# A change to a kernel

A Trainium2 kernel in Tile for eight cores. Each change is traced through the code before it is run; then its result is given, and at the end why.

## The inputs

From the reference program:

~~~python
kernel_name = 'mk_seq_preln_d1_jaxref_r4_cc7249'
~~~

The reference program's inputs, by name, type and shape, before any split over the cores:

~~~text
L0_attn_x: bfloat16 [16, 512, 256]
L0_attn_Wq: bfloat16 [256, 256]
L0_attn_bq: bfloat16 [256]
L0_attn_Wk: bfloat16 [256, 256]
L0_attn_bk: bfloat16 [256]
L0_attn_Wv: bfloat16 [256, 256]
L0_attn_bv: bfloat16 [256]
L0_attn_Wo: bfloat16 [256, 256]
L0_ffn_router_w: bfloat16 [8, 256]
L0_ffn_router_b: bfloat16 [8]
L0_ffn_temperature: bfloat16 [1]
L0_ffn_wg: bfloat16 [8, 256, 512]
L0_ffn_wp: bfloat16 [8, 256, 512]
L0_ffn_wo: bfloat16 [8, 512, 256]
~~~

## The kernel

This version passes the check below.

~~~python
from concourse import mybir
from concourse.masks import make_identity
FP = mybir.dt.float32
BF = mybir.dt.bfloat16
U32 = mybir.dt.uint32
A = mybir.ActivationFunctionType
O = mybir.AluOpType
X = mybir.AxisListType.X
CAP = 192
def input_shard_spec():
    return {"L0_attn_x": (("core_a", "core_b", "hbm"), None, None)}
def kernel(tc, ins, outs):
    nc = tc.nc
    v, s, g_, pe = nc.vector, nc.scalar, nc.gpsimd, nc.tensor
    x = ins["L0_attn_x"]
    out = outs[0]
    ALL = [list(range(8))]
    with tc.sbuf_pool(name="const", bufs=1) as cp, tc.sbuf_pool(name="work", bufs=2) as wp_, \
            tc.psum_pool(name="pm", bufs=2) as pm:
        xs = cp.tile([128, 8, 256], BF, name="xs")
        wn = {}
        for nm in ("k", "q"):
            wn[nm] = cp.tile([128, 2, 256], BF, name="wn" + nm)
        def ldx(b):
            nc.sync.dma_start(out=xs[:, 4 * b:4 * b + 4, :], in_=x[b].rearrange("(c p) e -> p c e", p=128))
        ldx(0)
        for nm in ("k", "q"):
            s.dma_start(out=wn[nm][:], in_=ins["L0_attn_W" + nm][:, :].rearrange("(c p) e -> p c e", p=128))
        wv_n = cp.tile([128, 2, 256], BF, name="wvn")
        s.dma_start(out=wv_n[:], in_=ins["L0_attn_Wv"][:, :].rearrange("(c p) e -> p c e", p=128))
        bqk = {}
        for nm in ("q", "k"):
            t = cp.tile([128, 4], BF, name=f"b{nm}")
            g_.memset(t[:], 0.0)
            src = ins["L0_attn_b" + nm][:].rearrange("(g i d) -> i d g", g=4, i=4)
            for i in range(4):
                nc.sync.dma_start(out=t[32 * i:32 * i + 16, :], in_=src[i])
            bqk[nm] = t
        bv = cp.tile([128, 256], BF, name="bv")
        s.dma_start(out=bv[:], in_=ins["L0_attn_bv"][:].partition_broadcast(128))
        ldx(1)
        wo_n = cp.tile([128, 2, 256], BF, name="won")
        nc.sync.dma_start(out=wo_n[:], in_=ins["L0_attn_Wo"][:, :].rearrange("(c p) e -> p c e", p=128))
        rb = cp.tile([128, 8], BF, name="rb")
        nc.sync.dma_start(out=rb[:], in_=ins["L0_ffn_router_b"][:].partition_broadcast(128))
        tmp = cp.tile([128, 1], BF, name="tmp")
        nc.sync.dma_start(out=tmp[:], in_=ins["L0_ffn_temperature"][:].partition_broadcast(128))
        rw_n = cp.tile([8, 256], BF, name="rwn")
        nc.sync.dma_start(out=rw_n[:], in_=ins["L0_ffn_router_w"][:, :])
        xrT = []
        for b in range(2):
            t = cp.tile([128, 2, 512], BF, name=f"xrT{b}")
            nc.sync.dma_start_transpose(out=t[:], in_=x[b])
            xrT.append(t)
        wg = cp.tile([128, 8, 2, 512], BF, name="wg")
        wpp = cp.tile([128, 8, 2, 512], BF, name="wpp")
        wo = cp.tile([128, 8, 4, 256], BF, name="wo")
        for e in range(8):
            nc.sync.dma_start(out=wg[:, e], in_=ins["L0_ffn_wg"][e].rearrange("(c p) f -> p c f", p=128))
            nc.sync.dma_start(out=wpp[:, e], in_=ins["L0_ffn_wp"][e].rearrange("(c p) f -> p c f", p=128))
            nc.sync.dma_start(out=wo[:, e], in_=ins["L0_ffn_wo"][e].rearrange("(c p) f -> p c f", p=128))
        ident = cp.tile([128, 128], BF, name="ident")
        make_identity(nc, ident[:])
        halfc = cp.tile([128, 4], FP, name="halfc")
        g_.memset(halfc[:], -0.5)
        ind = cp.tile([128, 4], FP, name="ind")
        sel4 = ident[:].rearrange("p (a b) -> p a b", a=4)
        for r in (16, 17, 18):
            v.tensor_reduce(ind[:, r - 16:r - 15], sel4[:, :, r], X, O.add)
        augq = cp.tile([128, 512], BF, name="augq")
        augk = cp.tile([128, 512], BF, name="augk")
        g_.memset(augq[:], 0.0)
        g_.memset(augk[:], 0.0)
        v.tensor_copy(augq[:, 0:1], ind[:, 0:1])
        v.tensor_copy(augq[:, 511:512], ind[:, 1:2])
        v.tensor_scalar(augk[:], augk[:], ind[:, 2:3], None, O.add)
        v.tensor_scalar(augk[:, 511:512], ind[:, 0:1], -4.0e9, ind[:, 2:3], O.mult, O.add)
        v.tensor_scalar(augk[:, 0:1], ind[:, 1:2], -4.0e9, ind[:, 2:3], O.mult, O.add)
        aug = {"q": augq, "k": augk}
        bqkf = {}
        for nm in ("q", "k"):
            t = cp.tile([128, 4], FP, name=f"bf{nm}")
            g_.tensor_copy(t[:], bqk[nm][:])
            bqkf[nm] = t
        identf = cp.tile([128, 128], FP, name="identf")
        g_.tensor_copy(identf[:], ident[:])
        ones = cp.tile([128, 128], FP, name="ones")
        g_.memset(ones[:], 1.0)
        onesb = cp.tile([128, 128], BF, name="onesb")
        g_.memset(onesb[:], 1.0)
        io8i = cp.tile([128, 8], mybir.dt.int32, name="io8i")
        g_.iota(io8i[:], pattern=[[1, 8]], base=0, channel_multiplier=0)
        io8 = cp.tile([128, 8], FP, name="io8")
        g_.tensor_copy(io8[:], io8i[:])
        triu = cp.tile([128, 128], BF, name="triu")
        g_.memset(triu[:], 1.0)
        g_.affine_select(out=triu[:], in_=triu[:], pattern=[[1, 128]], base=0, channel_multiplier=-1, compare_op=O.is_gt, fill=0.0)
        ioci = cp.tile([128, CAP], mybir.dt.int32, name="ioci")
        g_.iota(ioci[:], pattern=[[1, CAP]], base=0, channel_multiplier=0)
        ioc = cp.tile([128, CAP], BF, name="ioc")
        g_.tensor_copy(ioc[:], ioci[:])
        invT = cp.tile([128, 1], FP, name="invT")
        sumrw = cp.tile([128, 8], FP, name="sumrw")
        rwT = cp.tile([128, 2, 8], BF, name="rwT")
        woT = cp.tile([128, 2, 272], BF, name="woT")
        wvT = cp.tile([128, 2, 256], BF, name="wvT")
        wT = {}
        for nm in ("k", "q"):
            wT[nm] = cp.tile([128, 2, 16, 32], BF, name="wT" + nm)
            g_.memset(wT[nm][:], 0.0)
        def mm(shape, dt=FP, nm="mm"):
            return pm.tile(list(shape), dt, name=nm, tag="mm")
        def prep_qk(nm, eng):
            pt = mm([128, 2, 256], BF)
            for c in range(2):
                for f in range(2):
                    pe.transpose(pt[:, c, 128 * f:128 * f + 128], wn[nm][:, f, 128 * c:128 * c + 128], ident[:])
            src = pt[:].rearrange("p c (h d) -> p c h d", h=16)
            (s.copy if eng is s else v.tensor_copy)(wT[nm][:, :, :, 0:16], src)
        def prep_v():
            pt = mm([128, 2, 256], BF)
            for c in range(2):
                for f in range(2):
                    pe.transpose(pt[:, c, 128 * f:128 * f + 128], wv_n[:, f, 128 * c:128 * c + 128], ident[:])
            s.copy(wvT[:], pt[:])
        def prep_o():
            pt = mm([128, 2, 256], BF)
            for c in range(2):
                for f in range(2):
                    pe.transpose(pt[:, c, 128 * f:128 * f + 128], wo_n[:, f, 128 * c:128 * c + 128], ident[:])
            v.tensor_copy(woT[:, :, 0:256], pt[:])
            ptr = mm([128, 2, 8], BF)
            for c in range(2):
                pe.transpose(ptr[:, c, :], rw_n[:, 128 * c:128 * c + 128], ident[0:8, 0:8])
            v.tensor_copy(rwT[:], ptr[:])
        def prep_r():
            pM = mm([128, 3, 8])
            for c in range(2):
                for f in range(2):
                    pe.matmul(pM[:, c, :], wo_n[:, f, 128 * c:128 * c + 128], rwT[:, f, :], start=f == 0, stop=f == 1)
            for f in range(2):
                pe.matmul(pM[:, 2, :], onesb[:], rwT[:, f, :], start=f == 0, stop=f == 1)
            mh = wp_.tile([128, 2, 8], FP, name="mh")
            v.tensor_copy(woT[:, :, 256:264], pM[:, 0:2, :])
            v.tensor_copy(mh[:], woT[:, :, 256:264])
            v.tensor_tensor(woT[:, :, 264:272], pM[:, 0:2, :], mh[:], O.subtract)
            v.tensor_copy(sumrw[:], pM[:, 2, :])
            v.tensor_scalar(invT[:], tmp[:], 0.1, None, O.max)
            v.reciprocal(invT[:], invT[:])
        def lnstats(src):
            st = wp_.tile([128, 4, 6], FP, name="st")
            mv = wp_.tile([128, 4, 2], FP, name="mv")
            rs = wp_.tile([128, 4], FP, name="rs")
            for c in range(4):
                v.bn_stats(st[:, c, :], src[:, c, :])
                v.bn_aggr(mv[:, c, :], st[:, c, :])
            g_.tensor_scalar(rs[:], mv[:, :, 1], 1e-5, None, O.add)
            g_.tensor_tensor(rs[:], rs[:], halfc[:], O.pow)
            return mv, rs
        def lnapply(src, dst, mv, rs, eng):
            for c in range(4):
                eng.tensor_scalar(dst[:, c, :], src[:, c, :], mv[:, c, 0:1], rs[:, c:c + 1], O.subtract, O.mult)
        def tr_tok(src, dst, copy):
            pt = mm([128, 2, 512], BF)
            for e in range(2):
                for c in range(4):
                    pe.transpose(pt[:, e, 128 * c:128 * c + 128], src[:, c, 128 * e:128 * e + 128], ident[:])
            copy(dst[:], pt[:])
        ap_cm = tc.sbuf_pool(name="att", bufs=1)
        ap_ = ap_cm.__enter__()
        qT, kT, vA, xT1 = [], [], [], []
        for b in range(2):
            qT.append(ap_.tile([128, 4, 512], BF, name=f"qt{b}"))
            kT.append(ap_.tile([128, 4, 512], BF, name=f"kt{b}"))
            va = ap_.tile([128, 4, 16, 17], BF, name=f"va{b}")
            g_.memset(va[:, :, :, 16:17], 1.0)
            vA.append(va)
            xT1.append(ap_.tile([128, 2, 512], BF, name=f"xT{b}"))
        def ln1(b, eng):
            xn = ap_.tile([128, 4, 256], BF, name="xn", bufs=1)
            src = xs[:, 4 * b:4 * b + 4]
            lnapply(src, xn, *lnstats(src), eng)
            return xn
        def qk(b, gi, nm):
            dst = qT[b] if nm == "q" else kT[b]
            ps = mm([128, 512])
            for c in range(2):
                pe.matmul(ps[:], wT[nm][:, c, 4 * gi:4 * gi + 4, :].rearrange("p a b -> p (a b)"), xT1[b][:, c, :], start=c == 0, stop=c == 1)
            v.scalar_tensor_tensor(dst[:, gi, :], ps[:], bqkf[nm][:, gi:gi + 1], aug[nm][:], O.add, O.add)
        def vproj(b, t2):
            ps = mm([128, 2, 256])
            for t in range(2):
                for c in range(2):
                    pe.matmul(ps[:, t, :], xT1[b][:, c, 128 * (2 * t2 + t):128 * (2 * t2 + t) + 128], wvT[:, c, :], start=c == 0, stop=c == 1)
            v.tensor_tensor(vA[b][:, 2 * t2:2 * t2 + 2, :, 0:16], ps[:].rearrange("p t (h d) -> p t h d", h=16),
                            bv[:].rearrange("p (h d) -> p h d", h=16).unsqueeze(1).to_broadcast([128, 2, 16, 16]), O.add)
        mine = [cp.tile([128, 1024], BF, name=f"mine{b}") for b in range(2)]
        rcp = cp.tile([128, 2, 4, 2, 8], FP, name="rcp")
        attk = [cp.tile([128, 4, 256], BF, name=f"attk{b}") for b in range(2)]
        def scores(u):
            b, gi, kc = u
            tiles = []
            for pr in range(2):
                ps = psc.tile([128, 2, 512], FP, name="ps", tag="ps")
                tiles.append(ps)
                for j in range(2):
                    r = 32 * (2 * pr + j)
                    pe.matmul(ps[:, j, :], kT[b][r:r + 32, gi, 128 * kc:128 * kc + 128], qT[b][r:r + 32, gi, :],
                              start=True, stop=True, tile_position=(r, 0))
            return tiles
        def exps(tiles):
            out_ = []
            for ps in tiles:
                p = ap_.tile([128, 2, 512], BF, name="p", bufs=15)
                s.activation(p[:], ps[:], A.Exp, scale=0.25)
                out_.append(p)
            return out_
        def pv(b, gi, pr, pts):
            po = mm([128, 4, 2, 17])
            for j in range(2):
                for t in range(4):
                    for k in range(4):
                        pe.matmul(po[:, t, j, :], pts[k][pr][:, j, 128 * t:128 * t + 128], vA[b][:, k, 4 * gi + 2 * pr + j, :],
                                  start=k == 0, stop=k == 3)
            rc = rcp[:, b, gi, pr, :].rearrange("p (t i) -> p t i", t=4)
            v.reciprocal(rc, po[:, :, :, 16])
            h = 4 * gi + 2 * pr
            v.tensor_tensor(attk[b][:, :, 16 * h:16 * h + 32].rearrange("p t (i d) -> p t i d", i=2), po[:, :, :, 0:16],
                            rc.unsqueeze(3).to_broadcast([128, 4, 2, 16]), O.mult)
        def wt(nm, shape=(128, 4, 8), dt=FP):
            return wp_.tile(list(shape), dt, name=nm)
        def b4(a):
            return a.unsqueeze(2).to_broadcast([128, 4, 8])
        def b8(a):
            return a.unsqueeze(1).to_broadcast([128, 4, 8])
        res = [None, None]
        def after(b, tail):
            ev = s.copy if tail else v.tensor_copy
            st = {}
            def s_att():
                st["aT"] = wp_.tile([128, 2, 512], BF, name="aT", bufs=1)
                tr_tok(attk[b], st["aT"], ev)
                st["x1"] = wp_.tile([128, 4, 256], FP, name="x1")
                st["L"] = wt("L")
            def s_wo(t):
                def go():
                    ps = mm([128, 272])
                    for c in range(2):
                        pe.matmul(ps[:], st["aT"][:, c, 128 * t:128 * t + 128], woT[:, c, :], start=c == 0, stop=False)
                    for c in range(2):
                        pe.matmul(ps[:, 256:264], xrT[b][:, c, 128 * t:128 * t + 128], rwT[:, c, :], start=False, stop=c == 1)
                    v.tensor_tensor(st["x1"][:, t, :], ps[:, 0:256], xs[:, 4 * b + t, :], O.add)
                    v.tensor_reduce(st["L"][:, t, :], ps[:, 256:272].rearrange("p (a e) -> p e a", a=2), X, O.add)
                return go
            def s_ln():
                mv, rs = lnstats(st["x1"])
                st["xn"] = wp_.tile([128, 4, 256], BF, name="xn2")
                L = st["L"]
                t1 = wt("t1")
                v.tensor_tensor(t1[:], b4(mv[:, :, 0]), b8(sumrw[:]), O.mult)
                v.tensor_tensor(L[:], L[:], t1[:], O.subtract)
                v.tensor_tensor(L[:], L[:], b4(rs[:]), O.mult)
                v.tensor_tensor(L[:], L[:], b8(rb[:]), O.add)
                rm = wt("rm", (128, 4))
                v.tensor_reduce(rm[:], L[:], X, O.max)
                v.tensor_tensor(L[:], L[:], b4(rm[:]), O.subtract)
                lnapply(st["x1"], st["xn"], mv, rs, v if tail else g_)
            def s_c1():
                pt = mm([32, 128])
                pe.transpose(pt[:], st["L"][:].rearrange("p a b -> p (a b)"), identf[:])
                st["cm"] = wt("cm", (32, 1))
                v.tensor_reduce(st["cm"][:], pt[:], X, O.max)
            def s_c2():
                pt1 = mm([1, 32])
                pe.transpose(pt1[:], st["cm"][:], identf[0:32, 0:32])
                st["cm1"] = wt("cm1", (1, 8))
                v.tensor_reduce(st["cm1"][:], pt1[:].rearrange("p (a b) -> p b a", a=4), X, O.max)
            def s_c3():
                pcm = mm([128, 8])
                pe.matmul(pcm[:], ones[0:1, :], st["cm1"][:], start=True, stop=True)
                L = st["L"]
                v.tensor_tensor(L[:], L[:], b8(pcm[:]), O.subtract)
                st["K"] = wt("K")
                s.activation(st["K"][:], L[:], A.Exp, scale=invT[:])
                st["r"] = wt("rsk", (128, 4))
                st["c"] = wt("csk", (128, 8))
                st["G"] = wt("G")
            def s_acc():
                st["acc"] = wp_.tile([128, 4, 256], FP, name="acc")
                g_.tensor_tensor(st["acc"][:], st["x1"][:], st["xn"][:], O.add)
            def s_it(it):
                def go():
                    K, r, c, G = st["K"], st["r"], st["c"], st["G"]
                    if it:
                        v.tensor_tensor(G[:], K[:], b8(c[:]), O.mult)
                    v.tensor_reduce(r[:], (G if it else K)[:], X, O.add)
                    v.reciprocal(r[:], r[:])
                    pc = mm([128, 8])
                    for t in range(4):
                        pe.matmul(pc[:], r[:, t:t + 1].to_broadcast([128, 128]), K[:, t, :], start=t == 0, stop=t == 3)
                    v.reciprocal(c[:], pc[:])
                return go
            def s_top():
                K, r, c, G = st["K"], st["r"], st["c"], st["G"]
                v.tensor_tensor(G[:], K[:], b8(c[:]), O.mult)
                v.tensor_tensor(G[:], G[:], b4(r[:]), O.mult)
                m8 = wt("m8")
                ix = wt("ix", dt=U32)
                for t in range(4):
                    v.max(m8[:, t, :], G[:, t, :])
                    v.max_index(ix[:, t, :], m8[:, t, :], G[:, t, :])
                ixf = wt("ixf", (128, 4, 2))
                v.tensor_copy(ixf[:], ix[:, :, 0:2])
                o1 = wt("o1")
                m = wt("m", dt=BF)
                v.tensor_tensor(o1[:], b8(io8[:]), b4(ixf[:, :, 0]), O.is_equal)
                v.tensor_tensor(m[:], b8(io8[:]), b4(ixf[:, :, 1]), O.is_equal)
                v.tensor_tensor(m[:], o1[:], m[:], O.add)
                st["m"] = m
                pr = mm([128, 4, 8])
                pe.matmul(pr[:], triu[:], m[:], start=True, stop=False)
                for d in range(1, 4):
                    pe.matmul(pr[:, d:4, :], onesb[:], m[:, 0:4 - d, :], start=False, stop=d == 3)
                rk = wt("rk")
                v.scalar_tensor_tensor(rk[:], pr[:], 1.0, m[:], O.add, O.mult)
                v.tensor_scalar(rk[:], rk[:], -1.0, None, O.add)
                oh = wp_.tile([128, 4, 8, CAP], BF, name="oh")
                for e in range(8):
                    for t in range(4):
                        v.tensor_scalar(oh[:, t, e, :], ioc[:], rk[:, t, e:e + 1], None, O.is_equal)
                q = wt("q", (128, 4))
                v.tensor_reduce(q[:], G[:], X, O.add)
                v.tensor_scalar(q[:], q[:], 1e-8, 1e-8, O.add, O.mult)
                v.tensor_tensor(q[:], q[:], m8[:, :, 0], O.add)
                v.tensor_tensor(q[:], q[:], m8[:, :, 1], O.add)
                v.reciprocal(q[:], q[:])
                v.tensor_tensor(G[:], G[:], m[:], O.mult)
                gw = wt("gw", dt=BF)
                v.tensor_tensor(gw[:], G[:], b4(q[:]), O.mult)
                res[b] = (st["xn"], st["acc"], gw, oh)
            return [s_att] + [s_wo(t) for t in range(4)] + [s_ln, s_c1, s_c2, s_c3, s_acc] + [s_it(i) for i in range(3)] + [s_top]
        xn = ln1(0, v)
        prep_qk("k", s)
        prep_qk("q", s)
        tr_tok(xn, xT1[0], v.tensor_copy)
        qk(0, 0, "k")
        qk(0, 0, "q")
        units = [(b, gi, kc) for b in range(2) for gi in range(4) for kc in range(4)]
        bg = {}
        def at(n, f):
            bg.setdefault(n, []).append(f)
        at(0, prep_v)
        at(0, lambda: vproj(0, 0))
        at(1, lambda: vproj(0, 1))
        for gi in (1, 2, 3):
            at(4 * gi - 3, lambda gi=gi: qk(0, gi, "k"))
            at(4 * gi - 2, lambda gi=gi: qk(0, gi, "q"))
        xnb = []
        at(0, lambda: xnb.append(ln1(1, g_)))
        at(6, lambda: tr_tok(xnb[0], xT1[1], v.tensor_copy))
        at(7, prep_o)
        at(8, prep_r)
        at(10, lambda: vproj(1, 0))
        at(11, lambda: vproj(1, 1))
        at(11, lambda: qk(1, 0, "k"))
        at(12, lambda: qk(1, 0, "q"))
        for gi in (1, 2, 3):
            at(4 * gi + 9, lambda gi=gi: qk(1, gi, "k"))
            at(4 * gi + 10, lambda gi=gi: qk(1, gi, "q"))
        for n, f in enumerate(after(0, False)):
            at(18 + n, f)
        EN = {mybir.EngineType.PE, mybir.EngineType.Activation}
        psc_cm = tc.psum_pool(name="psc", bufs=3)
        psc = psc_cm.__enter__()
        with tc.manual_schedule(engines=EN):
            pend = scores(units[0])
            pts = {}
            for n, u in enumerate(units):
                nxt = scores(units[n + 1]) if n + 1 < len(units) else None
                pts.setdefault(n // 4, []).append(exps(pend))
                if n >= 4 and n % 4 < 2:
                    m = n // 4 - 1
                    pv(m // 4, m % 4, n % 4, pts[m])
                for f in bg.get(n, []):
                    f()
                pend = nxt
            for pr in range(2):
                pv(1, 3, pr, pts[7])
        psc_cm.__exit__(None, None, None)
        ap_cm.__exit__(None, None, None)
        tp_cm = tc.sbuf_pool(name="tail", bufs=1, reuse_waits="tile")
        tp_ = tp_cm.__enter__()
        every = [tp_.tile([128, 8, 1024], BF, name=f"every{b}") for b in range(2)]
        pt_cm = tc.psum_pool(name="ptl", bufs=6, reuse_waits="tile")
        ptl = pt_cm.__enter__()
        def tm(shape, dt=FP):
            return ptl.tile(list(shape), dt, name="tm", tag="tm")
        def sparse(b, xn, acc, gw, oh):
            ohf = oh[:].rearrange("p t e s -> p t (e s)")
            gsp = mm([128, 12, 2])
            for T in range(12):
                for t in range(4):
                    e0 = 2 * (T // 3)
                    pe.matmul(gsp[:, T, :], ohf[:, t, 128 * T:128 * T + 128], gw[:, t, e0:e0 + 2], start=t == 0, stop=t == 3)
            gs = tp_.tile([128, 12, 2], FP, name="gs")
            v.tensor_copy(gs[:], gsp[:])
            ohT = tp_.tile([128, 12, 512], BF, name="ohT", bufs=1)
            Y = tp_.tile([128, 12, 256], BF, name="Y", bufs=1)
            for ep in range(4):
                H = []
                for e in (2 * ep, 2 * ep + 1):
                    pgt = mm([128, 2, CAP])
                    for d in range(2):
                        for t in range(4):
                            pe.matmul(pgt[:, d, :], xn[:, t, 128 * d:128 * d + 128], oh[:, t, e, :], start=t == 0, stop=t == 3)
                    xg = tp_.tile([128, 2, CAP], BF, name="xg", bufs=3)
                    s.copy(xg[:], pgt[:])
                    h = tp_.tile([128, 4, CAP], BF, name="h", bufs=3)
                    H.append(h)
                    for f2 in range(2):
                        pg = tm([128, 2, CAP])
                        pp = tm([128, 2, CAP])
                        for f in range(2):
                            for w, dst in ((wg, pg), (wpp, pp)):
                                for c in range(2):
                                    pe.matmul(dst[:, f, :], w[:, e, c, 128 * (2 * f2 + f):128 * (2 * f2 + f) + 128], xg[:, c, :], start=c == 0, stop=c == 1)
                        rg = tp_.tile([128, 2, CAP], BF, name="rg", bufs=3)
                        s.activation(rg[:], pg[:], A.Relu)
                        v.tensor_tensor(h[:, 2 * f2:2 * f2 + 2, :], pp[:], rg[:], O.mult)
                for half in range(2):
                    pT = mm([128, 2, 512], BF) if half else mm([128, 512], BF)
                    tiles = (3 * ep + 1, 3 * ep + 2) if half else (3 * ep,)
                    for k, T in enumerate(tiles):
                        for t in range(4):
                            o = pT[:, k, 128 * t:128 * t + 128] if half else pT[:, 128 * t:128 * t + 128]
                            pe.transpose(o, ohf[:, t, 128 * T:128 * T + 128], ident[:])
                    (v.tensor_copy)(ohT[:, tiles[0]:tiles[-1] + 1, :], pT[:] if half else pT[:].unsqueeze(1))
                y0 = tm([128, 256])
                y1 = tm([128, 256])
                y2 = tm([128, 256])
                for f in range(4):
                    pe.matmul(y0[:], H[0][:, f, 0:128], wo[:, 2 * ep, f, :], start=f == 0, stop=f == 3)
                for f in range(4):
                    pe.matmul(y1[0:64, :], H[0][:, f, 128:192], wo[:, 2 * ep, f, :], start=f == 0, stop=f == 3, tile_position=(0, 0))
                    pe.matmul(y1[64:128, :], H[1][:, f, 0:64], wo[:, 2 * ep + 1, f, :], start=f == 0, stop=f == 3, tile_position=(0, 64))
                for f in range(4):
                    pe.matmul(y2[:], H[1][:, f, 64:192], wo[:, 2 * ep + 1, f, :], start=f == 0, stop=f == 3)
                T = 3 * ep
                s.mul(Y[:, T, :], y0[:], gs[:, T, 0:1])
                s.mul(Y[0:64, T + 1, :], y1[0:64, :], gs[0:64, T + 1, 0:1])
                s.mul(Y[64:128, T + 1, :], y1[64:128, :], gs[64:128, T + 1, 1:2])
                s.mul(Y[:, T + 2, :], y2[:], gs[:, T + 2, 1:2])
            for t in range(4):
                po = tm([128, 256])
                for T in range(12):
                    pe.matmul(po[:], ohT[:, T, 128 * t:128 * t + 128], Y[:, T, :], start=T == 0, stop=T == 11)
                v.tensor_tensor(mine[b][:].rearrange("p (t d) -> p t d", t=4)[:, t, :], po[:], acc[:, t, :], O.add)
        def send(b):
            with tc.collective(replica_groups=ALL, shared_outs=[every[b][:]], sems=1) as cc:
                (recv,) = cc.sems
                cc.remote_dma_broadcast_einops(every[b][:], mine[b][:], remote_sem=recv, repeat="R p f -> S p R f")
                cc.wait_inc(recv, 16, acquire=[every[b][:]])
            for r in range(8):
                nc.sync.dma_start(out=out[2 * r + b].rearrange("(t p) d -> p t d", p=128),
                                  in_=every[b][:, r, :].rearrange("p (t d) -> p t d", t=4))
        for f in after(1, True):
            f()
        for b in range(2):
            sparse(b, *res[b])
        send(0)
        send(1)
        pt_cm.__exit__(None, None, None)
        tp_cm.__exit__(None, None, None)
~~~

## The check

Each version is built for the chip and then run in the instruction-level simulator with its race detector on. The run must end, and the outputs must be finite and agree with the reference within bounds. A version can fail by a data race, a semaphore race, a deadlock, NaN or inf, wrong values, a read of memory that it has not written, or a refusal by the build. The simulator fills memory that was never written with NaN and refuses most reads of bytes that still belong to an earlier tile. Tile gives a tile its slot at its first write; tiles of one tag take their slots in the order in which the code first writes them, while other ready work may be reordered; a deadlock over slots is found when the kernel is built.

## Change 1, to the kernel above

~~~diff
--- before.py
+++ after.py
@@ -242,20 +242,27 @@
                 tr_tok(attk[b], st["aT"], ev)
                 st["x1"] = wp_.tile([128, 4, 256], FP, name="x1")
                 st["L"] = wt("L")
-            def s_wo(t):
+                st["st"] = wt("st", (128, 4, 6))
+                st["mv"] = wt("mv", (128, 4, 2))
+                st["rs"] = wt("rs", (128, 4))
+                st["xn"] = wp_.tile([128, 4, 256], BF, name="xn2")
+            def s_wo(ts):
                 def go():
-                    ps = mm([128, 272])
-                    for c in range(2):
-                        pe.matmul(ps[:], st["aT"][:, c, 128 * t:128 * t + 128], woT[:, c, :], start=c == 0, stop=False)
-                    for c in range(2):
-                        pe.matmul(ps[:, 256:264], xrT[b][:, c, 128 * t:128 * t + 128], rwT[:, c, :], start=False, stop=c == 1)
-                    v.tensor_tensor(st["x1"][:, t, :], ps[:, 0:256], xs[:, 4 * b + t, :], O.add)
-                    v.tensor_reduce(st["L"][:, t, :], ps[:, 256:272].rearrange("p (a e) -> p e a", a=2), X, O.add)
+                    for t in ts:
+                        ps = mm([128, 272])
+                        for c in range(2):
+                            pe.matmul(ps[:], st["aT"][:, c, 128 * t:128 * t + 128], woT[:, c, :], start=c == 0, stop=False)
+                        for c in range(2):
+                            pe.matmul(ps[:, 256:264], xrT[b][:, c, 128 * t:128 * t + 128], rwT[:, c, :], start=False, stop=c == 1)
+                        v.tensor_tensor(st["x1"][:, t, :], ps[:, 0:256], xs[:, 4 * b + t, :], O.add)
+                        v.tensor_reduce(st["L"][:, t, :], ps[:, 256:272].rearrange("p (a e) -> p e a", a=2), X, O.add)
+                        v.bn_stats(st["st"][:, t, :], st["x1"][:, t, :])
+                        v.bn_aggr(st["mv"][:, t, :], st["st"][:, t, :])
                 return go
             def s_ln():
-                mv, rs = lnstats(st["x1"])
-                st["xn"] = wp_.tile([128, 4, 256], BF, name="xn2")
-                L = st["L"]
+                mv, rs, L = st["mv"], st["rs"], st["L"]
+                g_.tensor_scalar(rs[:], mv[:, :, 1], 1e-5, None, O.add)
+                g_.tensor_tensor(rs[:], rs[:], halfc[:], O.pow)
                 t1 = wt("t1")
                 v.tensor_tensor(t1[:], b4(mv[:, :, 0]), b8(sumrw[:]), O.mult)
                 v.tensor_tensor(L[:], L[:], t1[:], O.subtract)
@@ -264,20 +271,17 @@
                 rm = wt("rm", (128, 4))
                 v.tensor_reduce(rm[:], L[:], X, O.max)
                 v.tensor_tensor(L[:], L[:], b4(rm[:]), O.subtract)
-                lnapply(st["x1"], st["xn"], mv, rs, v if tail else g_)
+                lnapply(st["x1"], st["xn"], mv, rs, g_)
+                g_.tensor_tensor(st["x1"][:], st["x1"][:], st["xn"][:], O.add)
             def s_c1():
-                pt = mm([32, 128])
-                pe.transpose(pt[:], st["L"][:].rearrange("p a b -> p (a b)"), identf[:])
-                st["cm"] = wt("cm", (32, 1))
-                v.tensor_reduce(st["cm"][:], pt[:], X, O.max)
+                pt = mm([8, 4, 128])
+                for t in range(4):
+                    pe.transpose(pt[:, t, :], st["L"][:, t, :], identf[:])
+                st["cm"] = wt("cm", (8, 1))
+                v.tensor_reduce(st["cm"][:], pt[:].rearrange("p a b -> p (a b)"), X, O.max)
             def s_c2():
-                pt1 = mm([1, 32])
-                pe.transpose(pt1[:], st["cm"][:], identf[0:32, 0:32])
-                st["cm1"] = wt("cm1", (1, 8))
-                v.tensor_reduce(st["cm1"][:], pt1[:].rearrange("p (a b) -> p b a", a=4), X, O.max)
-            def s_c3():
                 pcm = mm([128, 8])
-                pe.matmul(pcm[:], ones[0:1, :], st["cm1"][:], start=True, stop=True)
+                pe.matmul(pcm[:], st["cm"][:].to_broadcast([8, 128]), identf[0:8, 0:8], start=True, stop=True)
                 L = st["L"]
                 v.tensor_tensor(L[:], L[:], b8(pcm[:]), O.subtract)
                 st["K"] = wt("K")
@@ -285,29 +289,33 @@
                 st["r"] = wt("rsk", (128, 4))
                 st["c"] = wt("csk", (128, 8))
                 st["G"] = wt("G")
-            def s_acc():
-                st["acc"] = wp_.tile([128, 4, 256], FP, name="acc")
-                g_.tensor_tensor(st["acc"][:], st["x1"][:], st["xn"][:], O.add)
+                st["R"] = wt("R", dt=BF)
+                v.tensor_reduce(st["r"][:], st["K"][:], X, O.add)
+                v.reciprocal(st["r"][:], st["r"][:])
+                v.tensor_tensor(st["R"][:], st["K"][:], b4(st["r"][:]), O.mult)
             def s_it(it):
                 def go():
                     K, r, c, G = st["K"], st["r"], st["c"], st["G"]
-                    if it:
-                        v.tensor_tensor(G[:], K[:], b8(c[:]), O.mult)
-                    v.tensor_reduce(r[:], (G if it else K)[:], X, O.add)
-                    v.reciprocal(r[:], r[:])
                     pc = mm([128, 8])
                     for t in range(4):
-                        pe.matmul(pc[:], r[:, t:t + 1].to_broadcast([128, 128]), K[:, t, :], start=t == 0, stop=t == 3)
+                        pe.matmul(pc[:], onesb[:], st["R"][:, t, :], start=t == 0, stop=t == 3)
                     v.reciprocal(c[:], pc[:])
+                    v.tensor_tensor(G[:], K[:], b8(c[:]), O.mult)
+                    if it < 2:
+                        v.tensor_reduce(r[:], G[:], X, O.add)
+                        v.reciprocal(r[:], r[:])
+                        v.tensor_tensor(st["R"][:], K[:], b4(r[:]), O.mult)
+                    else:
+                        s_m()
                 return go
-            def s_top():
-                K, r, c, G = st["K"], st["r"], st["c"], st["G"]
-                v.tensor_tensor(G[:], K[:], b8(c[:]), O.mult)
+            def s_m():
+                r, G = st["r"], st["G"]
                 v.tensor_tensor(G[:], G[:], b4(r[:]), O.mult)
                 m8 = wt("m8")
                 ix = wt("ix", dt=U32)
                 for t in range(4):
                     v.max(m8[:, t, :], G[:, t, :])
+                for t in range(4):
                     v.max_index(ix[:, t, :], m8[:, t, :], G[:, t, :])
                 ixf = wt("ixf", (128, 4, 2))
                 v.tensor_copy(ixf[:], ix[:, :, 0:2])
@@ -316,7 +324,10 @@
                 v.tensor_tensor(o1[:], b8(io8[:]), b4(ixf[:, :, 0]), O.is_equal)
                 v.tensor_tensor(m[:], b8(io8[:]), b4(ixf[:, :, 1]), O.is_equal)
                 v.tensor_tensor(m[:], o1[:], m[:], O.add)
-                st["m"] = m
+                st["m"], st["m8"] = m, m8
+                st["oh"] = [wp_.tile([128, 4, 2, CAP], BF, name=f"oh{k}") for k in range(4)]
+            def s_top():
+                G, m, m8 = st["G"], st["m"], st["m8"]
                 pr = mm([128, 4, 8])
                 pe.matmul(pr[:], triu[:], m[:], start=True, stop=False)
                 for d in range(1, 4):
@@ -324,10 +335,8 @@
                 rk = wt("rk")
                 v.scalar_tensor_tensor(rk[:], pr[:], 1.0, m[:], O.add, O.mult)
                 v.tensor_scalar(rk[:], rk[:], -1.0, None, O.add)
-                oh = wp_.tile([128, 4, 8, CAP], BF, name="oh")
-                for e in range(8):
-                    for t in range(4):
-                        v.tensor_scalar(oh[:, t, e, :], ioc[:], rk[:, t, e:e + 1], None, O.is_equal)
+                st["rk"] = rk
+                s_oh(0)()
                 q = wt("q", (128, 4))
                 v.tensor_reduce(q[:], G[:], X, O.add)
                 v.tensor_scalar(q[:], q[:], 1e-8, 1e-8, O.add, O.mult)
@@ -337,8 +346,14 @@
                 v.tensor_tensor(G[:], G[:], m[:], O.mult)
                 gw = wt("gw", dt=BF)
                 v.tensor_tensor(gw[:], G[:], b4(q[:]), O.mult)
-                res[b] = (st["xn"], st["acc"], gw, oh)
-            return [s_att] + [s_wo(t) for t in range(4)] + [s_ln, s_c1, s_c2, s_c3, s_acc] + [s_it(i) for i in range(3)] + [s_top]
+                res[b] = (st["xn"], st["x1"], gw, st["oh"])
+            def s_oh(k):
+                def go():
+                    for e in range(2):
+                        for t in range(4):
+                            v.tensor_scalar(st["oh"][k][:, t, e, :], ioc[:], st["rk"][:, t, 2 * k + e:2 * k + e + 1], None, O.is_equal)
+                return go
+            return [s_att, s_wo((0, 1)), s_wo((2, 3)), s_ln, s_c1, s_c2] + [s_it(i) for i in range(3)] + [s_top] + [s_oh(k) for k in (1, 2, 3)]
         xn = ln1(0, v)
         prep_qk("k", s)
         prep_qk("q", s)
@@ -369,7 +384,7 @@
             at(4 * gi + 10, lambda gi=gi: qk(1, gi, "q"))
         for n, f in enumerate(after(0, False)):
             at(18 + n, f)
-        EN = {mybir.EngineType.PE, mybir.EngineType.Activation}
+        EN = {mybir.EngineType.PE, mybir.EngineType.Activation, mybir.EngineType.DVE}
         psc_cm = tc.psum_pool(name="psc", bufs=3)
         psc = psc_cm.__enter__()
         with tc.manual_schedule(engines=EN):
@@ -395,66 +410,88 @@
         ptl = pt_cm.__enter__()
         def tm(shape, dt=FP):
             return ptl.tile(list(shape), dt, name="tm", tag="tm")
-        def sparse(b, xn, acc, gw, oh):
-            ohf = oh[:].rearrange("p t e s -> p t (e s)")
-            gsp = mm([128, 12, 2])
-            for T in range(12):
-                for t in range(4):
-                    e0 = 2 * (T // 3)
-                    pe.matmul(gsp[:, T, :], ohf[:, t, 128 * T:128 * T + 128], gw[:, t, e0:e0 + 2], start=t == 0, stop=t == 3)
-            gs = tp_.tile([128, 12, 2], FP, name="gs")
-            v.tensor_copy(gs[:], gsp[:])
-            ohT = tp_.tile([128, 12, 512], BF, name="ohT", bufs=1)
+        def sparse(b):
+            xn, acc, gw, oh = res[b]
+            gs = tp_.tile([128, 12, 2], FP, name="gs", bufs=2)
+            ohT = tp_.tile([128, 12, 512], BF, name="ohT", bufs=2)
             Y = tp_.tile([128, 12, 256], BF, name="Y", bufs=1)
-            for ep in range(4):
-                H = []
-                for e in (2 * ep, 2 * ep + 1):
-                    pgt = mm([128, 2, CAP])
-                    for d in range(2):
-                        for t in range(4):
-                            pe.matmul(pgt[:, d, :], xn[:, t, 128 * d:128 * d + 128], oh[:, t, e, :], start=t == 0, stop=t == 3)
-                    xg = tp_.tile([128, 2, CAP], BF, name="xg", bufs=3)
-                    s.copy(xg[:], pgt[:])
-                    h = tp_.tile([128, 4, CAP], BF, name="h", bufs=3)
-                    H.append(h)
-                    for f2 in range(2):
-                        pg = tm([128, 2, CAP])
-                        pp = tm([128, 2, CAP])
-                        for f in range(2):
-                            for w, dst in ((wg, pg), (wpp, pp)):
-                                for c in range(2):
-                                    pe.matmul(dst[:, f, :], w[:, e, c, 128 * (2 * f2 + f):128 * (2 * f2 + f) + 128], xg[:, c, :], start=c == 0, stop=c == 1)
-                        rg = tp_.tile([128, 2, CAP], BF, name="rg", bufs=3)
-                        s.activation(rg[:], pg[:], A.Relu)
-                        v.tensor_tensor(h[:, 2 * f2:2 * f2 + 2, :], pp[:], rg[:], O.mult)
-                for half in range(2):
-                    pT = mm([128, 2, 512], BF) if half else mm([128, 512], BF)
-                    tiles = (3 * ep + 1, 3 * ep + 2) if half else (3 * ep,)
-                    for k, T in enumerate(tiles):
-                        for t in range(4):
-                            o = pT[:, k, 128 * t:128 * t + 128] if half else pT[:, 128 * t:128 * t + 128]
-                            pe.transpose(o, ohf[:, t, 128 * T:128 * T + 128], ident[:])
-                    (v.tensor_copy)(ohT[:, tiles[0]:tiles[-1] + 1, :], pT[:] if half else pT[:].unsqueeze(1))
-                y0 = tm([128, 256])
-                y1 = tm([128, 256])
-                y2 = tm([128, 256])
+            xg, H = {}, {}
+            ohf = [o[:].rearrange("p t e s -> p t (e s)") for o in oh]
+            def gates():
+                gsp = mm([128, 12, 2])
+                for T in range(12):
+                    k = T // 3
+                    for t in range(4):
+                        pe.matmul(gsp[:, T, :], ohf[k][:, t, 128 * (T % 3):128 * (T % 3) + 128], gw[:, t, 2 * k:2 * k + 2], start=t == 0, stop=t == 3)
+                return lambda: v.tensor_copy(gs[:], gsp[:])
+            def gather(e):
+                pgt = tm([128, 2, CAP])
+                for d in range(2):
+                    for t in range(4):
+                        pe.matmul(pgt[:, d, :], xn[:, t, 128 * d:128 * d + 128], oh[e // 2][:, t, e % 2, :], start=t == 0, stop=t == 3)
+                xg[e] = tp_.tile([128, 2, CAP], BF, name="xg", bufs=3)
+                H[e] = tp_.tile([128, 4, CAP], BF, name="h", bufs=4)
+                return lambda: s.copy(xg[e][:], pgt[:])
+            def gp(e, f2):
+                pg = tm([128, 2, CAP])
+                pp = tm([128, 2, CAP])
+                for w, dst in ((wg, pg), (wpp, pp)):
+                    for f in range(2):
+                        for c in range(2):
+                            pe.matmul(dst[:, f, :], w[:, e, c, 128 * (2 * f2 + f):128 * (2 * f2 + f) + 128], xg[e][:, c, :], start=c == 0, stop=c == 1)
+                def ev():
+                    rg = tp_.tile([128, 2, CAP], BF, name="rg", bufs=3)
+                    s.activation(rg[:], pg[:], A.Relu)
+                    v.tensor_tensor(H[e][:, 2 * f2:2 * f2 + 2, :], pp[:], rg[:], O.mult)
+                return ev
+            def trans(ep, half):
+                tiles = (3 * ep + 1, 3 * ep + 2) if half else (3 * ep,)
+                pT = mm([128, len(tiles), 512], BF)
+                for k, T in enumerate(tiles):
+                    for t in range(4):
+                        pe.transpose(pT[:, k, 128 * t:128 * t + 128], ohf[ep][:, t, 128 * (T % 3):128 * (T % 3) + 128], ident[:])
+                return lambda: v.tensor_copy(ohT[:, tiles[0]:tiles[-1] + 1, :], pT[:])
+            def yy(ep):
+                y0, y1, y2 = tm([128, 256]), tm([128, 256]), tm([128, 256])
+                H0, H1 = H[2 * ep], H[2 * ep + 1]
                 for f in range(4):
-                    pe.matmul(y0[:], H[0][:, f, 0:128], wo[:, 2 * ep, f, :], start=f == 0, stop=f == 3)
+                    pe.matmul(y0[:], H0[:, f, 0:128], wo[:, 2 * ep, f, :], start=f == 0, stop=f == 3)
                 for f in range(4):
-                    pe.matmul(y1[0:64, :], H[0][:, f, 128:192], wo[:, 2 * ep, f, :], start=f == 0, stop=f == 3, tile_position=(0, 0))
-                    pe.matmul(y1[64:128, :], H[1][:, f, 0:64], wo[:, 2 * ep + 1, f, :], start=f == 0, stop=f == 3, tile_position=(0, 64))
+                    pe.matmul(y1[0:64, :], H0[:, f, 128:192], wo[:, 2 * ep, f, :], start=f == 0, stop=f == 3, tile_position=(0, 0))
+                    pe.matmul(y1[64:128, :], H1[:, f, 0:64], wo[:, 2 * ep + 1, f, :], start=f == 0, stop=f == 3, tile_position=(0, 64))
                 for f in range(4):
-                    pe.matmul(y2[:], H[1][:, f, 64:192], wo[:, 2 * ep + 1, f, :], start=f == 0, stop=f == 3)
-                T = 3 * ep
-                s.mul(Y[:, T, :], y0[:], gs[:, T, 0:1])
-                s.mul(Y[0:64, T + 1, :], y1[0:64, :], gs[0:64, T + 1, 0:1])
-                s.mul(Y[64:128, T + 1, :], y1[64:128, :], gs[64:128, T + 1, 1:2])
-                s.mul(Y[:, T + 2, :], y2[:], gs[:, T + 2, 1:2])
-            for t in range(4):
+                    pe.matmul(y2[:], H1[:, f, 64:192], wo[:, 2 * ep + 1, f, :], start=f == 0, stop=f == 3)
+                def ev():
+                    T = 3 * ep
+                    s.mul(Y[:, T, :], y0[:], gs[:, T, 0:1])
+                    s.mul(Y[0:64, T + 1, :], y1[0:64, :], gs[0:64, T + 1, 0:1])
+                    s.mul(Y[64:128, T + 1, :], y1[64:128, :], gs[64:128, T + 1, 1:2])
+                    s.mul(Y[:, T + 2, :], y2[:], gs[:, T + 2, 1:2])
+                return ev
+            def comb(t):
                 po = tm([128, 256])
                 for T in range(12):
                     pe.matmul(po[:], ohT[:, T, 128 * t:128 * t + 128], Y[:, T, :], start=T == 0, stop=T == 11)
-                v.tensor_tensor(mine[b][:].rearrange("p (t d) -> p t d", t=4)[:, t, :], po[:], acc[:, t, :], O.add)
+                return lambda: v.tensor_tensor(mine[b][:].rearrange("p (t d) -> p t d", t=4)[:, t, :], po[:], acc[:, t, :], O.add)
+            seq = [lambda: gather(0), lambda: gather(1), gates]
+            for ep in range(4):
+                for e in (2 * ep, 2 * ep + 1):
+                    seq += [lambda e=e: gp(e, 0), lambda e=e: gp(e, 1)]
+                    if e == 2 * ep and ep:
+                        seq.append(lambda ep=ep: yy(ep - 1))
+                    if e + 2 < 8:
+                        seq.append(lambda e=e: gather(e + 2))
+                    seq.append(lambda ep=ep, e=e: trans(ep, e % 2))
+            seq.append(lambda: yy(3))
+            seq += [lambda t=t: comb(t) for t in range(4)]
+            ev = None
+            for f in seq:
+                nev = f()
+                if ev:
+                    ev()
+                ev = nev
+                yield
+            ev()
         def send(b):
             with tc.collective(replica_groups=ALL, shared_outs=[every[b][:]], sems=1) as cc:
                 (recv,) = cc.sems
@@ -463,10 +500,16 @@
             for r in range(8):
                 nc.sync.dma_start(out=out[2 * r + b].rearrange("(t p) d -> p t d", p=128),
                                   in_=every[b][:, r, :].rearrange("p (t d) -> p t d", t=4))
-        for f in after(1, True):
-            f()
-        for b in range(2):
-            sparse(b, *res[b])
+        with tc.manual_schedule(engines=EN):
+            gen = sparse(0)
+            for f in after(1, True):
+                f()
+                for _ in range(2):
+                    next(gen, None)
+            for _ in gen:
+                pass
+            for _ in sparse(1):
+                pass
         send(0)
         send(1)
         pt_cm.__exit__(None, None, None)
~~~

### Trace

1. The hunks in order.
 - `after`: `st`, `mv`, `rs`, `xn2` are now made in `s_att`. `s_wo(ts)` takes two token tiles and also does `bn_stats`/`bn_aggr`.
 - `s_ln`: only `rs` on GpSimd, then `x1 += xn` in place. `acc` is gone.
 - `s_c1`/`s_c2`: four [128,8] transposes into `[8, 4, 128]`, then one broadcast matmul. `s_c3` is gone.
 - `s_it`: matmul with `onesb` against a new bf16 tile `R`. `s_m` is split from `s_top`. `oh` becomes four tiles `oh0..oh3`.
 - `EN` gains the DVE.
 - `sparse` becomes a generator with delayed evacuation. `gs` and `ohT` have 2 buffers, `h` has 4, and the gather moves from tag `mm` to `tm`.
 - The tail interleaves `after(1, True)` with `sparse(0)` under `manual_schedule`, then runs `sparse(1)`.

2. Tags `st`, `mv`, `rs` in `wp_`. Do the new `wt("st", ...)` tiles collide with those of `lnstats`? The four users in order are `ln1(0)`, `ln1(1)`, `after(0)`, `after(1)`, with 2 slots. By n=18 both `ln1` calls have had their last readers traced. `x1` and `xn2` of b=0 stay live through `sparse(0)` while b=1 takes the second slot. Two buffers cover two live tiles, so this closes.

3. `x1` as residual. `lnapply(st["x1"], st["xn"], mv, rs, g_)` reads `x1`, then `g_.tensor_tensor(st["x1"][:], st["x1"][:], st["xn"][:], O.add)` overwrites it. Every earlier reader (`bn_stats`, `lnapply`) is traced before, and the only later reader is `comb` as `acc`, which needs the sum. Correct.

4. Column maximum. `pt` is 4·128·4 = 2048 B, exactly one PSUM bank. `cm` is (8, 1), the maximum over all 512 tokens. The matmul with lhsT `cm` broadcast to [8,128] and rhs `identf[0:8, 0:8]` gives `cm[e]` on every partition. Same value as before.

5. Iteration. Previously Σ r·K was formed in fp32; now `R = K·r` is rounded to bf16 and summed by `onesb`. G after iteration 2 is K·c, then `s_m` multiplies by r from the second reduction, as the old three iterations did. Only the rounding of R differs; whether a near tie flips cannot be read from the code.

6. DVE in `EN`, first block. `psc` has 3 slots: the second tile of `scores(n+1)` waits for `exp` of unit n on ScalarE, whose queue needs no DVE instruction traced later. Each `mm` tile there is evacuated within its own function. `after(0)` has 13 functions at n = 18..30, below 32, so `res[0]` is set before the tail. No cycle.

7. Tail `mm` slots (2). Could a delayed `mm` eviction block `after(1)`? Two generator steps follow each function. The sequence is 0 gather, 1 gather, 2 gates, 3 and 4 gp, 5 gather, 6 trans, 7 and 8 gp, 9 gather, 10 trans, 11 and 12 gp, 13 yy(0), 14 gather, 15 trans, 16 and 17 gp, 18 gather, 19 trans.
 - Before `s_wo((2, 3))` step 3 is pending, a `tm` item.
 - Before `s_it(2)` step 15, a `trans`, is pending, and `s_it(2)` needs just one `mm` tile.
 - Before `s_oh(1)` step 19 is pending, and it needs none.
 At most two `mm` tiles are live, so no deadlock.

8. Tail `tm` slots (6). The worst neighbours are gp (2) with yy (3), five live. `xg` has 3 slots and at most two or three live. `h` has 4: H[0], H[1] are last read in `yy(0)` at step 13, while H[2], H[3] are allocated at steps 5 and 9. The fifth, H[4], is allocated at 14 and first written after that. Closed.

9. Space. Growth is `ohT` +12288 and `h` +1536, against 8192 freed from `acc`. The tail pool is about 32768+24576+6144+2304+6144+2304 ≈ 74 KB, with const near 83 KB and work near 42 KB. That is about 195 KiB against the roughly 208 KiB that the Trainium skill's SBUF page calls usable, so it fits.

10. Delayed evacuation against consumers. The loop is `nev = f()`, then `if ev: ev()`. So item k's evacuation is traced after item k+1's matmuls. Does every consumer lie at least two items after its producer?
 - `gather(0)` at 0 is evacuated in step 1 and read at 3. Good. `gather(1)` at 1 is evacuated in step 2. Good.
 - `gather(2)` at 5 is evacuated in 6 and read at 11. Good.
 - `gp(1,1)` at 8 is evacuated in 9, and `yy(0)` is at 13. Good.
 - `gates` at 2 is evacuated in 3; `gs` is read from step 14. Good.
 - `gp(7,1)` is followed by `trans(3,1)` (no gather, since 7+2 is not below 8), in which its eviction is traced; `yy(3)` comes next. Good.
 - `trans(3,1)` is evacuated in the `yy(3)` step, before `comb(0)`. Good.

11. The last producer. `seq.append(lambda: yy(3))` is followed directly by `seq += [lambda t=t: comb(t) for t in range(4)]`. In the trip for `comb(0)`, `f()` first issues `pe.matmul(po[:], ohT[:, T, ...], Y[:, T, :], ...)` for T = 0..11. Only then does `ev()` run the `s.mul(Y[:, T, :], y0[:], ...)` group with `T = 3 * ep` = 9, covering T = 9, 10, 11. Does anything else write Y[:, 9:12, :] sooner? The `ev` of `yy(0)`, `yy(1)`, `yy(2)` write 0..2, 3..5, 6..8 only. Y has no memset.

12. Could dependency tracking put it right? Dependencies follow trace order: the read comes first, so the later `s.mul` becomes a write after a read and waits for `comb(0)`. PE and ScalarE are also both in `EN`, keeping code order. In `sparse(0)` Y is a fresh tile, so `comb(0)` reads 3·256 bf16 per partition that this tile never received. Those bytes are either never written or left by tiles of the closed `att` pool. `comb(1..3)` follow the `ev()` and read good data.

13. Does that order deadlock? `s.mul` waits for `comb(0)`; `comb(0)` needs a sixth-or-lower `tm` slot beside y0, y1, y2 and waits for nothing from that `s.mul`. The run reaches the read.

14. Ranking. The certain fault on every schedule is `comb(0)` of `sparse(0)` reading Y tiles 9 to 11 before their only writers. The bf16 `R` rounding is merely possible and would show only at the outputs. The forecast is a read of memory the tile has not written; NaN in `po` would be its sequel if the read itself were let through.

Verdict before the run: it reads memory that it has not written, or goes out of bounds (chance of passing: 3 in 100).

### Result

The version read memory that it had not written, or went out of bounds.

~~~text
concourse.bass_interp.WorkerFailure: Worker process crashed during simulation: 1 (exit code 1), 2 (exit code 1), 3 (exit code 1), 4 (exit code 1), 5 (exit code 1), 6 (exit code 1), 7 (exit code 1), 8 (exit code 1)
Worker 1 raised RuntimeError: Attempt to read data for sbuf tensor Y_1521 (id: 168) accessed memory that's uninitialized
(The other workers' errors are in this exception's `raised`, and on stderr.)
~~~

## Trying a fix

Steps 11 and 12 of the trace found this fault. `Y_1521` is the tile `Y`, whose planes 9 to 11 `comb(0)` reads; worker 1 names it as uninitialized. A repair must trace the evacuation of `yy(3)` before the matmuls of `comb(0)` that read those planes; an empty item between `yy(3)` and `comb(0)` does so in both batches.

~~~diff
--- before.py
+++ after.py
@@ -483,5 +483,5 @@
                         seq.append(lambda e=e: gather(e + 2))
                     seq.append(lambda ep=ep, e=e: trans(ep, e % 2))
-            seq.append(lambda: yy(3))
+            seq += [lambda: yy(3), lambda: None]
             seq += [lambda t=t: comb(t) for t in range(4)]
             ev = None
~~~

The empty item returns `None`, so its trip only runs the four `s.mul` calls of `yy(3)`; `if ev` then skips it in `comb(0)`'s trip, and the last `ev` is still that of `comb(3)`. No tile is added, and y0, y1 and y2 lose their readers sooner, so slots only loosen. The build had passed. The remaining risk is numerical: bf16 `R` may flip a near tie in the top two, which the first fault would have hidden. Chance of passing: 84 in 100.

The patched version passed the check.

The run confirms the cause, and that the in-place `x1` and the bf16 `R` stay within the check's bounds; nothing was run on a chip. The patch cures the fault: it moves four `s.mul` calls ahead of `comb(0)` in code order. It gives up nothing of the change, since the matmuls for T = 0 to 8 need not wait for those calls. Calling the pending `ev()` before `comb(0)` inside the loop would serve as well.

## Why change 1 failed

A read depends only on writes that stand before it in code order, because dependencies are recorded instruction by instruction in that order; a write issued later can only wait for the read. The original kernel was protected because each `s.mul` group stood inside the `ep` loop, before the combining matmuls.

A chip (not run) would be harmed: `comb(0)` would multiply stale SBUF bytes, making the results of the first 128 tokens of each sequence unreliable.

The trace in hindsight. Steps 10 to 12 decided it: step 10 set the rule that evacuation trails by one item, step 11 applied it to the last producer, and step 12 showed that tracking cannot reverse it. The forecast named the right fault.

Step 5 is false in "multiplies by r from the second reduction": reductions stand in `s_c2`, `s_it(0)` and `s_it(1)`, so `s_m` uses the third. Step 9's list of growth is incomplete: the second `gs` buffer adds 96 bytes per partition and the two `R` tiles 64 bytes each, too little to change its conclusion. Step 1's "only `rs` on GpSimd" holds for the statistics alone, because `lnapply` and the sum in `s_ln` run on `g_` too.

The first run confirms that the build and slot allocation got through, as steps 6 to 9 expected. The rounding doubt of step 5 was not settled by that failure; the patched version keeps the bf16 `R`, and it passed.

To carry over. When a loop delays each item's evacuation until after the next item's matmuls, check every adjacent pair of items, above all where one phase ends and the next begins, for a consumer that directly follows its producer.
